# A change to a kernel

A Trainium2 kernel in raw Bass. Each change is traced through the code before it is run; then its result is given, and at the end why.

## The inputs

From the reference program:

~~~python
kernel_name = 'mk_conv_attn_hybrid_d2_conv_nchw768_r4_b6fe8a'
~~~

The reference program's inputs, by name, type and shape:

~~~text
x: float32 [4, 192, 16, 16]
L0_conv_w1: float32 [2, 8, 24, 24]
L0_conv_b1: float32 [2, 8, 24]
L0_conv_w2: float32 [2, 8, 24, 24]
L0_conv_b2: float32 [2, 8, 24]
L1_attn_w_qkv: float32 [192, 576]
L1_attn_b_qkv: float32 [576]
L1_attn_w_proj: float32 [192, 192]
L1_attn_b_proj: float32 [192]
L1_ffn_w_gate: float32 [192, 16]
L1_ffn_expert_bias: float32 [16]
L1_ffn_wg: float32 [16, 192, 384]
L1_ffn_wu: float32 [16, 192, 384]
L1_ffn_wd: float32 [16, 384, 192]
L1_ffn_swg: float32 [192, 384]
L1_ffn_swu: float32 [192, 384]
L1_ffn_swd: float32 [384, 192]
~~~

## The kernel

This version passes the check below. Parts that the changes do not touch are left out, as marked.

~~~python
from contextlib import ExitStack
import numpy as np
import concourse.bass as bass
from concourse import mybir
F32 = mybir.dt.float32
BF16 = mybir.dt.bfloat16
F16 = mybir.dt.float16
F32R = mybir.dt.float32r
I32 = mybir.dt.int32
U32 = mybir.dt.uint32
ALU = mybir.AluOpType
ACT = mybir.ActivationFunctionType
AX = mybir.AxisListType
B, C, H, W = 4, 192, 16, 16
N = H * W
TOK = B * N
NT = TOK // 128
# ... lines 18 to 27 left out
HEADS, HD = 12, 16
QUAD = 4
QUADS = HEADS // QUAD
UNITS = 2 * QUADS
LEAD = 3
SPAN = B * UNITS
SCALE = HD ** -0.5
E, TOPK, FF = 16, 2, 384
# ... lines 36 to 50 left out
SPECTRAL = 2 * 2 * 768 + 3 * N + 4 * C + 3 * B * C + GROUPS * 2 * GC + 2 * GROUPS * B * MODES + B * 2 * C + GROUPS * 129 + 2 * MODES
# ... lines 52 to 57 left out
LOGIT_PARTS = [range(2 * b, 2 * b + 2) for b in range(B)]
# ... lines 59 to 74 left out
def constants():
# ... lines 76 to 79 left out
    forward = np.concatenate([np.cos(angle), -np.sin(angle)], 1) / np.sqrt(N)
    twice = np.where((k2.ravel() == 0) | (k2.ravel() == W // 2), 1.0, 2.0)[:, None]
    real, imag = twice * np.cos(angle).T / np.sqrt(N), -twice * np.sin(angle).T / np.sqrt(N)
    order = np.arange(N).reshape(N // 4, 4).T.ravel()
    inverse = np.zeros((128, 3, N))
# ... lines 85 to 96 left out
    before = (p[:, None] < p[None, :]) * 1.0
    upto = (p[:, None] <= p[None, :]) * 1.0
    g = np.concatenate([before, np.ones((128, 128)), upto[:, :E]], 1)
# ... lines 100 to 102 left out
F_IDENT = F_INV + 3 * N
F_IOTA = F_IDENT + 128
# ... lines 105 to 108 left out
def program(nc, a, out):
    ctx = ExitStack()
    with ctx:
        def sb(name, shape, dt=F32):
            return ctx.enter_context(nc.sbuf_tensor(name, shape, dt))
        def sem(name):
            return ctx.enter_context(nc.semaphore(name))
# ... lines 116 to 120 left out
        ident = table(F_IDENT, F_IOTA)
# ... lines 122 to 125 left out
        before, ones, upto = cb[:, 0:128], cb[:, 128:256], cb[0:E, 256:256 + E]
# ... lines 127 to 143 left out
        inv = carve(3 * N).rearrange("p (k n) -> p k n", k=3)
# ... lines 145 to 156 left out
        wgate = sb("wgate", [128, 3, E])
        carve(0, E * GU + 4 * (GU + DN) + 4 * TILE - 40 * N)
        assert at[0] >= (E - LATE) * GU
        qk_sb = carve(2 * QUADS * 2 * N).rearrange("p (s m n) -> p s m n", s=2 * QUADS, m=2)
        q_shifted = carve(QUADS * N).rearrange("p (s n) -> p s n", s=QUADS)
        negmax = carve(QUADS * 2 * 128).rearrange("p (s q f) -> p s q f", s=QUADS, q=2)
        v_sb = carve(2 * 2 * HEADS * 32).rearrange("p (s k h d) -> p s k h d", s=2, k=2, h=HEADS)
        probs_flat = carve(2 * 8 * N)
        x_base = at[0]
        assert x_base == E * GU + 4 * (GU + DN) + 4 * TILE
        xT = carve(B * 2 * N).rearrange("p (b k n) -> p b k n", b=B, k=2)
# ... lines 168 to 174 left out
        probs = probs_flat.rearrange("p (s h k n) -> p s h k n", s=2, h=QUAD, k=2)
        o_sb = carve(2 * 3 * N).rearrange("p (s j n) -> p s j n", s=2, j=3)
        after_o = at[0]
        by_query = carve(N)
        recip = carve(N // 32)
        v_bias_rows = o_sb[:, 0].rearrange("p j n -> p (j n)")[:, 0:QUADS * 128].rearrange("p (j n) -> p j n", j=QUADS)
        den = carve(N)
# ... lines 182 to 198 left out
        x2T = carve(B * 2 * N, x_base).rearrange("p (b k n) -> p b k n", b=B, k=2)
        xhat2 = xhat
# ... lines 201 to 204 left out
        dense = carve(2 * 2 * N, after_xhat).rearrange("p (s m n) -> p s m n", s=2, m=2)
# ... lines 206 to 217 left out
        top = carve(NT * 8).rearrange("p (t k) -> p t k", t=NT)
# ... lines 219 to 222 left out
        member = carve(NT * E // 2).bitcast(BF16).rearrange("p (t e) -> p t e", t=NT)
# ... lines 224 to 236 left out
        xg = carve(2 * C, x_base + B * 2 * N).rearrange("p (s c) -> p s c", s=2)
# ... lines 238 to 247 left out
        out_T = carve(B * 2 * N).rearrange("p (b k n) -> p b k n", b=B, k=2)
# ... lines 249 to 255 left out
        grid = ctx.enter_context(nc.psum_tensor("grid", [128, QUAD, 512], F32))
        bank = [grid[:, i, :] for i in range(QUAD)] + [ctx.enter_context(nc.psum_tensor(f"bank{i}", [128, 512], F32)) for i in range(QUAD, 8)]
# ... lines 258 to 261 left out
        xT_done xT_ready v_bias_ready v_bias_done out_bias_ready first_done first_ready odd_rows_set dense_done dense_ready v_done v_ready smax_done smax_ready rT_done shift_ready
        st_done exp_ready pv_done by_query_ready recip_ready den_ready norm_ready proj_done attn_ready
        stats2 mv2 refined std2 rstd2 xhat2_ready xhat2_last xhat2_stored x2T_done x2T_ready
        logits_done gap_ready other_ready route member_ready tables_ready rank_done count_done base_done end_done inv_done
# ... lines 266 to 269 left out
        S = {n: sem(n) for n in names}
# ... lines 271 to 276 left out
        def loop_pairs(engine, step):
            with engine.Fori(1, SURE // 2) as i:
                step(2 * i, 0, i)
                step(2 * i + 1, 1, i)
            step(SURE, 0, SURE // 2)
            used = engine.value_load(used_i[0:1, 0:1], min_val=SURE, max_val=TILES)
            with engine.Fori(SURE // 2, PAIRS - 1) as i:
                with engine.If(used > 2 * i + 1):
                    step(2 * i + 1, 1, i)
                    step(2 * i + 2, 0, i + 1)
            with engine.If(used > TILES - 2):
                for t in range(TILES - 2, TILES):
                    step(t, t % 2, t // 2)
        def shared_banks(u):
            return ((2, 3), (0, 1), (6, 7), (0, 2), (1, 3), (0, 2))[u]
        def shared_down_bank(u):
            return bank[(3, 1, 7, 6)[u]]
        def outT_bank(b, k=0):
# ... lines 295 to 300 stand in the diff
        def attend_bank(quad):
            return bank[7 if quad == B * QUADS - 1 else 6]
        def out_bank(b):
            return bank[6 if b == B - 1 else 7]
        def max_bank(n, h):
            return bank[h if n == 0 else RING[(2 * n + h - 2) % 3]]
        def score_banks(n):
            i = 2 if n == SPAN - 2 else 0
            return slice(i, i + 2)
        def dense_quads(p):
            return [m for m in (2 * p + 1, 2 * p + 2) if m < B * QUADS]
        def dense_bank(p, form):
            if p == 0:
                return bank[(5, 6)[form]][:, 0:N]
            return bank[6][:, N:2 * N] if form else bank[7][:, 0:N]
        def wait_spread(engine, m):
            p = (m - 1) // 2
            copies = sum(len(dense_copies(c)) for c in range(p % 2, p + 1, 2))
# ... lines 319 to 324 left out
        def value_bank(b, h):
            if b == 0:
                return bank[RING[h]][:, 0:C]
            return bank[6][:, N:N + C] if h else bank[7][:, 0:C]
# ... lines 329 to 336 left out
        def load_blocks(queue, dst, src, sem, k):
# ... lines 338 to 340 left out
            for r in range(2):
                queue.dma_start(dst[i, :, r, o], block_k[r]).then_inc(sem, 16)
                queue.dma_start(dst[im, :, 1 - r, o], block_k[r]).then_inc(sem, 16)
        @block.sync
        def _(sp):
# ... lines 346 to 351 left out
            sp.dma_start(w2[GC:GC + 1, :, :, :], a["b2"].rearrange("r n o -> r (n o)").rearrange("r (q c) -> q r c", c=GC).unsqueeze(0)).then_inc(S["ld_w2"], 16)
# ... lines 353 to 366 left out
            with nc.allow_non_contiguous_dma(reason="a bias per row"):
                for part in range(2):
                    sp.dma_start(first_bias[0:128:2, part:part + 1], a["b_qkv"][part * C:part * C + 64].unsqueeze(1)).then_inc(S["ld_bias"], 16)
# ... lines 370 to 378 left out
            sp.dma_start(wgate[:, 0, :], a["w_gate"][0:128, :]).then_inc(S["ld_attn"], 16)
            sp.dma_start(wgate[64:128, 1, :], a["w_gate"][128:C, :]).then_inc(S["ld_attn"], 16)
            sp.dma_start(wgate[:, 2, :], a["expert_bias"].partition_broadcast(128)).then_inc(S["ld_attn"], 16)
# ... lines 382 to 436 left out
        def _(pool):
# ... lines 438 to 447 left out
            nc.gpsimd.memset(wgate[:, 1, :], 0.0).then_inc(S["w_zeroed"], 1)
# ... lines 449 to 458 left out
            nc.gpsimd.tensor_tensor(tok_b[:, :, :], tok[:, :, :],
                                    bproj_all[:, :].unsqueeze(1).broadcast_to([128, NT, C]), ALU.add).then_inc(S["tok_b_ready"], 1)
# ... lines 461 to 464 left out
            def store_rows(t):
                pool.dma_start(xhat_rows[128 * t:128 * t + 128, :], xhat2[:, t, :]).then_inc(S["xhat2_stored"], 16)
# ... lines 467 to 471 left out
            for b in range(B - 1):
                tiles = slice(2 * b, 2 * b + 2)
                root = rstd[:, tiles]
                pool.wait_ge(S["mv2"], 2 * b + 2)
                refine(nc.gpsimd.tensor_scalar(spread, meanvar[:, tiles, 1], EPS, None, ALU.add))
# ... lines 477 to 482 left out
                for t in range(2 * b, 2 * b + 2):
                    nc.gpsimd.tensor_scalar(xhat2[:, t, :], tok[:, t, :], meanvar[:, t, 0:1], rstd[:, t:t + 1],
# ... lines 485 to 488 left out
            for i, t in enumerate(LAST):
                pool.wait_ge(S["xhat2_last"], i + 1)
# ... lines 491 to 532 left out
        def _(act):
# ... lines 534 to 541 left out
            for b in range(B):
                act.wait_ge(S["spec_done"], 2 * b + 1)
                act.activation(spec[:, 0:2, b * MODES:(b + 1) * MODES],
                               bank[2 * b][:, 0:2 * MODES].rearrange("p (q m) -> p q m", q=2), ACT.Copy).then_inc(S["spec_act"], 1)
# ... lines 546 to 553 left out
            def token_major(s):
                pair, h = s // 2, s % 2
                act.wait_ge(S["tok_done"], s + 1)
                dst = tok[:, 4 * pair + h:4 * pair + h + 3:2, :].rearrange("p b (g i) -> p b g i", i=3)
                src = bank[s][:, 0:3 * 128].rearrange("p (i b g) -> p b g i", i=3, b=2)
                act.activation(dst, src, ACT.Copy).then_inc(S["tok_ready"], 1)
            def deviations(tiles, mv, std_sem):
                act.wait_ge(S[mv], tiles.stop)
                act.activation(std[:, tiles.start:tiles.stop], meanvar[:, tiles.start:tiles.stop, 1], ACT.Sqrt, bias=eps_col).then_inc(S[std_sem], 1)
            def xT_rows(b):
                act.wait_ge(S["xT_done"], b + 1)
                act.activation(xT[:, b, :, :], bank[4 + b][:, :].rearrange("p (k n) -> p k n", k=2), ACT.Copy).then_inc(S["xT_ready"], 1)
            def first_queries_keys():
                act.wait_ge(S["ld_bias"], 16 * 8)
                act.wait_ge(S["first_done"], 1)
                for part, src in enumerate((bank[4], bank[7])):
                    act.activation(qk_sb[:, 0, part], src[:, 0:N], ACT.Identity, bias=first_bias[:, part:part + 1]).then_inc(S["first_ready"], 1)
            def dense_rows(p):
                act.wait_ge(S["dense_done"], p + 1)
                if p >= 2:
                    wait_spread(act, dense_quads(p - 2)[0])
                for form, m in enumerate(dense_quads(p)):
                    j = m % QUADS
                    act.activation(dense[:, p % 2, form, :], dense_bank(p, form), ACT.Identity, bias=dense_bias[:, j:j + 1]).then_inc(S["dense_ready"], 1)
            def values(b):
                if b == 0:
                    act.wait_ge(S["filled"], FILL_SET)
                act.wait_ge(S["v_done"], b + 1)
                if b >= 2:
                    act.wait_ge(S["pv_done"], QUADS * (b - 1))
                for h in range(2):
# ... lines 585 to 590 stand in the diff
                if u >= 2:
                    act.wait_ge(S["hid_s_ready"], u - 1)
                act.activation(silu_s[u % 2], bank[shared_banks(u)[0]][:, :], ACT.Silu).then_inc(S["silu_s_ready"], 1)
            for s in range(2):
                token_major(s)
            deviations(HALVES[0], "mv_ready", "std_ready")
            for b in range(2):
                xT_rows(b)
            for s in range(2, 4):
                token_major(s)
            deviations(HALVES[1], "mv_ready", "std_ready")
            act.activation(warm, eps_col, ACT.Exp)
            first_queries_keys()
            dense_rows(0)
            values(0)
            dense_rows(1)
            for n in range(SPAN):
                b, u, quad = n // UNITS, n % UNITS, n // 2
# ... lines 609 to 614 stand in the diff
                        xT_rows(c)
                if n in DENSE_AT:
                    dense_rows(DENSE_AT.index(n))
                if n in VALUES_AT:
                    values(b + 1)
                if n in TOKENS_AT:
                    tokens_for_experts(TOKENS_AT.index(n))
            tokens_for_experts(2)
            act.activation(warm, eps_col, ACT.Sqrt)
            deviations(LAST, "mv2", "std2")
            act.activation(warm_silu, eps_col, ACT.Silu)
            tokens_for_experts(3)
            shared_silu(0)
            act.wait_ge(S["gap_ready"], 1)
            act.activation(small[:, 1, :], small[:, 0, :], ACT.Exp).then_inc(S["other_ready"], 1)
            shared_silu(1)
            shared_silu(2)
            def columns(t, p):
# ... lines 633 to 635 left out
                act.activation(xgT[:, p], bank[5][:, 0:256].rearrange("p (k n) -> p k n", k=2), ACT.Copy).then_inc(S["xgT_ready"], 1)
            def expert(t, h):
                return act.value_load(expert_i[0:1, bass.ds(2 * t + h, 1)], min_val=0, max_val=E - 1)
            def down_weights(t, p):
                if not (isinstance(t, int) and t < 2):
                    act.wait_ge(S["down_done"], t - 1)
                for h in range(2):
                    act.activation(w_dn[:, p, h, :], dn_e(expert(t, h)), ACT.Copy).then_inc(S["w_dn_ready"], 1)
# ... lines 644 to 648 left out
            def hidden_columns(t):
# ... lines 650 to 652 left out
                act.activation(hiddenT, bank[4][:, 0:FF], ACT.Copy).then_inc(S["hT_ready"], 1)
# ... lines 654 to 666 left out
            act.activation(w_gu[:, 0, 1, :], gu_e(expert(0, 1)), ACT.Copy).then_inc(S["w_gu_first"], 1)
# ... lines 668 to 676 left out
            act.activation(ended_act, eps_col, ACT.Copy).then_inc(S["loop_act"], 1)
            def first_share(t):
                act.wait_ge(back[t], 16)
                act.activation(y_back[:, t, 0, :], y_back[:, t, 0, :], ACT.Copy, scale=weight[:, t, 0:1]).then_inc(S["share_ready"], 1)
# ... lines 681 to 690 left out
            for b in range(B - 1):
                act.wait_ge(S["outT_done"], b + 1)
                act.activation(out_T[0:CH, b, :, :], outT_bank(b)[0:CH, :].rearrange("p (k n) -> p k n", k=2), ACT.Copy).then_inc(S["outT_ready"], 1)
            act.wait_ge(S["outT_done"], B)
            act.activation(out_T[0:CH, B - 1, 0, :], outT_bank(B - 1)[0:CH, 0:N], ACT.Copy).then_inc(S["outT_ready"], 1)
# ... lines 696 to 698 left out
        def _(dve):
# ... lines 700 to 710 left out
            def negate(w, loaded, count):
                dve.wait_ge(S[loaded], 16 * count)
# ... lines 713 to 722 left out
            for u, (v, dst) in enumerate(spectrum_units()):
# ... lines 724 to 727 left out
                vec.tensor_tensor(dst, v, c, ALU.subtract).then_inc(S["y_ready"], 1)
# ... lines 729 to 739 left out
            def statistics(tiles, sem_stats, sem_mv, ready):
                for t in tiles:
                    ready(t)
                    vec.bn_stats(stats[:, t, :], tok[:, t, :]).then_inc(S[sem_stats], 1)
                for t in tiles:
                    dve.wait_ge(S[sem_stats], t + 1)
                    vec.bn_aggr(meanvar[:, t, :], stats[:, t, :]).then_inc(S[sem_mv], 1)
            def normal(tiles, dst, part, sem_std, sem_rstd, sem_out):
                dve.wait_ge(S[sem_std], part + 1)
                vec.reciprocal(rstd[:, tiles.start:tiles.stop], std[:, tiles.start:tiles.stop]).then_inc(S[sem_rstd], 1)
                dve.wait_ge(S[sem_rstd], part + 1)
                for t in tiles:
                    vec.tensor_scalar(dst[:, t, :], tok[:, t, :], meanvar[:, t, 0:1], rstd[:, t:t + 1],
                                      ALU.subtract, ALU.mult).then_inc(S[sem_out], 1)
            def maxima(n):
# ... lines 755 to 757 left out
                if pair == 0 and g >= QUADS:
                    dve.wait_ge(S["rT_done"], g - QUADS + 1)
                for h in range(2):
                    dve.wait_ge(S["smax_done"], 2 * n + h + 1)
                    vec.tensor_reduce(negmax[:, g % QUADS, :, 64 * pair + 32 * h + SHIFT_ROW],
                                      max_bank(n, h).rearrange("p (q n) -> p q n", q=2), AX.X, ALU.max, negate=True).then_inc(S["smax_ready"], 1)
            def shift_queries(g):
                dve.wait_ge(S["rT_done"], g + 1)
                if g >= QUADS:
                    dve.wait_ge(S["st_done"], 2 * (g - QUADS) + 2)
                vec.tensor_tensor(q_shifted[:, g % QUADS], bank[5][:, 0:N], qk_sb[:, g % (2 * QUADS), 0], ALU.add).then_inc(S["shift_ready"], 1)
            steps = [0]
            def step(instruction):
                steps[0] += 1
                instruction.then_inc(S["route"], 1)
                dve.wait_ge(S["route"], steps[0])
            def per_tile(x, n=E):
                return x.unsqueeze(2).broadcast_to([128, NT, n])
# ... lines 776 to 788 stand in the diff
                dve.wait_ge(S["route"], steps[0])
                step(vec.tensor_copy(top_f[:, sl], top_i[:, sl, 0:TOPK]))
                step(vec.tensor_tensor(chosen[:, sl], iota[:, 0:E].unsqueeze(1).unsqueeze(1).broadcast_to([128, len(tiles), TOPK, E]),
                                       top_f[:, sl].unsqueeze(3).broadcast_to([128, len(tiles), TOPK, E]), ALU.is_equal))
                vec.tensor_tensor(member[:, sl], chosen[:, sl, 0, :], chosen[:, sl, 1, :], ALU.add).then_inc(S["member_ready"], 1)
            def normalise(quad):
                b, j = quad // QUADS, quad % QUADS
                pv = attend_bank(quad)[:, 0:N]
                dve.wait_ge(S["pv_done"], quad + 1)
                vec.transpose(by_query, pv).then_inc(S["by_query_ready"], 1)
                dve.wait_ge(S["by_query_ready"], quad + 1)
                vec.reciprocal(recip, by_query[:, HD::32]).then_inc(S["recip_ready"], 1)
                dve.wait_ge(S["recip_ready"], quad + 1)
                vec.transpose(den, recip.unsqueeze(2).broadcast_to([128, N // 32, 32])).then_inc(S["den_ready"], 1)
                dve.wait_ge(S["den_ready"], quad + 1)
                if b >= 2 and j == 0:
                    dve.wait_ge(S["proj_done"], b - 1)
                vec.tensor_tensor(o_sb[:, b % 2, j], pv, den, ALU.mult).then_inc(S["norm_ready"], 1)
# ... lines 807 to 816 left out
            for half in range(2):
                statistics(HALVES[half], "stats_ready", "mv_ready", lambda t: dve.wait_ge(S["tok_ready"], 2 * (t // 4) + t % 2 + 1))
                if half == 0:
                    add_input(2)
                    dve.wait_ge(S["ld_bias"], 16 * 8)
                    vec.tensor_copy(v_bias_rows, v_bias.unsqueeze(2).broadcast_to([128, QUADS, 128])).then_inc(S["v_bias_ready"], 1)
# ... lines 823 to 832 left out
            for n in range(SPAN):
                b, u = n // UNITS, n % UNITS
                out = [c for c in range(B - 1) if OUT_AT[c] + 1 == n]
                for c in out:
                    add_attention(c)
                    if c == B - 2:
                        statistics_of(c)
                if n % 2 and n + 1 < SPAN:
                    shift_queries((n + 1) // 2)
                if n + LEAD < SPAN:
                    maxima(n + LEAD)
                if n % 2 == 0 and n and n != SPAN - 4:
                    normalise(n // 2 - 1)
                for c in out:
                    if c < B - 2:
                        statistics_of(c)
                if n == LOGITS_AT[0] + 1:
# ... lines 850 to 857 stand in the diff
            for part in range(2, B):
                top_two(part)
            vec.tensor_tensor(small[:, 0, :], top[:, :, 1], top[:, :, 0], ALU.subtract).then_inc(S["gap_ready"], 1)
            def shared_hidden(u):
                dve.wait_ge(S["silu_s_ready"], u + 1)
                dve.wait_ge(S["su_done"], u + 1)
                if u == FC:
                    dve.wait_ge(S["shared_done"], 2)
                vec.tensor_tensor(hid_s[:, u % FC, :], silu_s[u % 2], bank[shared_banks(u)[1]][:, :], ALU.mult).then_inc(S["hid_s_ready"], 1)
            def shared_rows(u):
                dve.wait_ge(S["shared_done"], u + 1)
                vec.tensor_tensor(tok_b[:, 2 * u:2 * u + 2, :], tok[:, 2 * u:2 * u + 2, :],
                                  shared_down_bank(u)[:, 0:2 * C].rearrange("p (h c) -> p h c", h=2), ALU.add).then_inc(S["shared_ready"], 1)
            dve.wait_ge(S["count_done"], 1)
            step(vec.tensor_scalar(over[0:E, :], bank[4][0:E, 256:384], HALF / 2 - 0.5, ROUND * HALF, ALU.add, ALU.add))
            vec.tensor_scalar(padded[0:E, :], over[0:E, :], ROUND * HALF, None, ALU.subtract).then_inc(S["padded_ready"], 1)
            dve.wait_ge(S["base_done"], 1)
            step(vec.tensor_tensor(at_slot, chosen, bank[5][:, 0:NT * E].rearrange("p (t e) -> p t e", t=NT)
                                   .unsqueeze(2).broadcast_to([128, NT, TOPK, E]), ALU.mult))
            step(vec.reduce_sum(slot_f.rearrange("p (t k) -> p t k", t=NT), at_slot, AX.X))
            step(vec.tensor_scalar(slot_round, slot_f, 0.5 - TILE / 2, ROUND * TILE, ALU.add, ALU.add))
            put(vec.tensor_scalar(base_h, slot_round, ROUND * TILE, None, ALU.subtract))
            put(vec.scalar_tensor_tensor(part_h, slot_round, ROUND * TILE, slot_f, ALU.subtract, ALU.subtract))
# ... lines 881 to 883 left out
            step(vec.tensor_tensor(is_tile, first_slot_h.unsqueeze(1).broadcast_to([128, pairs, 32]),
                                   base_h.unsqueeze(2).broadcast_to([128, pairs, 32]), ALU.is_equal))
            vec.tensor_tensor(id_tile, is_tile, pair_id_h.unsqueeze(2).broadcast_to([128, pairs, 32]), ALU.mult).then_inc(S["id_tile_ready"], 1)
            dve.wait_ge(S["route"], steps[0])
            vec.tensor_tensor(is_part, iota_h.unsqueeze(1).broadcast_to([128, pairs, 128]),
                              part_h.unsqueeze(2).broadcast_to([128, pairs, 128]), ALU.is_equal).then_inc(S["is_part_ready"], 1)
# ... lines 890 to 940 left out
            put(vec.tensor_tensor(weight[:, :, 1], small[:, 1, :], weight[:, :, 0], ALU.mult))
# ... lines 942 to 964 left out
            vec.tensor_copy(out_T[0:CH, B - 1, 1, :], outT_bank(B - 1, 1)[0:CH, N:2 * N]).then_inc(S["last_half_ready"], 1)
        @block.tensor
        def _(pe):
            mm, tr = nc.tensor.matmul, nc.tensor.transpose
            pe.wait_ge(S["idle_set"], 1)
            for _ in range(IDLE):
                mm(bank[2 * B - 1][:, 0:512], idle_rows[:, 0:128], idle_rows, start=True, stop=True)
            pe.wait_ge(S["ld_fwd"], 16)
            pe.wait_ge(S["zeroed"], 4)
            for u in range(2 * B):
                b = u // 2
                for y in range(2):
                    if u % 2 == 0:
                        pe.wait_ge(S["folded_ready"], 2 * b + y + 1)
                    for q in range(2):
                        col = y * C + (2 * (u % 2) + q) * GC
                        at_mode = q * MODES + y * (MODES // 2)
                        for r in range(2):
                            last = mm(bank[u][IM * r:IM * r + IM, at_mode:at_mode + MODES // 2], folded[:, b, col:col + IM],
# ... lines 984 to 986 left out
            for v in range(2 * GROUPS):
# ... lines 988 to 994 left out
                mm(bank[4 + v % 4][:, 0:2 * MODES], w1[:, q, :, :], spec[:, q, bp * 2 * MODES:(bp + 1) * 2 * MODES],
# ... lines 996 to 999 left out
            for u, (dst, _) in enumerate(spectrum_units()):
# ... lines 1001 to 1004 left out
                for q in range(GROUPS):
                    if k < 2:
                        m = (2 * pair + k) * MODES
                        last = mm(dst[:, 2 * q * GC:2 * (q + 1) * GC], hid[:, q, m:m + MA], w2[:, q, :, :], start=True, stop=True)
                    else:
                        for bb in range(2):
                            m = (2 * pair + bb) * MODES + MA
                            for r in range(2):
                                last = mm(dst[IM * r:IM * r + MB, bb * C + q * GC:bb * C + (q + 1) * GC], hid[:, q, m:m + MB],
# ... lines 1014 to 1016 left out
            def inverse(z):
# ... lines 1018 to 1021 left out
                for j in range(2):
                    for k in range(3):
                        for bb in range(2):
                            b, rows = 2 * pair + bb, slice(0, 128 if k == 1 else MA)
                            y = y_high[:, b, :] if k == 1 else y_low[0:MA, b, :, k // 2, :]
                            last = mm(bank[4 + z][64 * bb:64 * bb + 64, j * C:(j + 1) * C], inv[rows, k, (2 * jj + j) * 64:(2 * jj + j) * 64 + 64],
                                      y, start=(k == 0), stop=(k == 2))
                last.then_inc(S["img_done"], 1)
            def token_major(s):
# ... lines 1031 to 1034 left out
                for i in range(3):
                    if s == 3 and i == 0:
                        pe.wait_ge(S["out_bias_ready"], 1)
                    last = tr(bank[s][:, 128 * i:128 * i + 128], img[:, pair, 256 * i + 128 * h:256 * i + 128 * h + 128], ident)
                last.then_inc(S["tok_done"], 1)
            def xhat_T(b):
# ... lines 1041 to 1044 left out
                for k in range(2):
                    for h in range(2):
                        last = tr(bank[4 + b][:, 256 * k + 128 * h:256 * k + 128 * h + 128], xhat[:, 2 * b + h, k * (C - 128):k * (C - 128) + 128], ident)
                last.then_inc(S["xT_done"], 1)
            def project_first():
# ... lines 1050 to 1052 left out
                dst = (bank[4][:, 0:N], bank[7][:, 0:N])
                for part in range(2):
                    mm(dst[part], w_first[:, part, :], xT[:, 0, part, :], start=True, stop=False)
                for part in range(2):
                    rows = slice(64 - 64 * part, 128 - 64 * part)
                    last = mm(dst[part], w_first[rows, 2, :], xT[rows, 0, 1 - part, :], start=False, stop=True)
                last.then_inc(S["first_done"], 1)
            values_made, dense_made, rows_made, attended = [0], [0], [0], [0]
            def wait_evicted():
                if values_made[0]:
                    pe.wait_ge(S["v_ready"], 2 * values_made[0])
                if dense_made[0]:
                    pe.wait_ge(S["dense_ready"], dense_made[0])
            def project_pair(p):
# ... lines 1067 to 1075 left out
                for form, m in enumerate(quads):
                    if form and attended[0]:
                        pe.wait_ge(S["norm_ready"], attended[0])
                    mm(dense_bank(p, form), w_d[:, form, m % QUADS].rearrange("p s n -> p (s n)"), xT[:, m // QUADS, form, :], start=True, stop=False)
                for form, m in enumerate(quads):
                    rows = slice(64 - 64 * form, 128 - 64 * form)
                    last = mm(dense_bank(p, form), w_d[rows, 2, m % QUADS].rearrange("p s n -> p (s n)"), xT[rows, m // QUADS, 1 - form, :], start=False, stop=True)
                last.then_inc(S["dense_done"], 1)
                dense_made[0] += len(quads)
            def project_v(b):
# ... lines 1086 to 1092 left out
                for h in range(2):
                    if h and attended[0]:
                        pe.wait_ge(S["norm_ready"], attended[0])
                    mm(value_bank(b, h), xT[:, b, h, 128 * h:128 * h + 128], w_v[:, h, :], start=True, stop=False)
                for h in range(2):
                    rows = slice(64 - 64 * h, 128 - 64 * h)
                    last = mm(value_bank(b, h), xT[rows, b, 1 - h, 128 * h:128 * h + 128], w_v[rows, 2, :], start=False, stop=True)
                last.then_inc(S["v_done"], 1)
                values_made[0] += 1
            def out_bias():
                pe.wait_ge(S["v_bias_ready"], 1)
                pe.wait_ge(S["ld_attn"], 9 * 16)
                for j in range(QUADS):
                    last = mm(bank[3][:, 0:C], v_bias_rows[:, j, :], wproj[:, j, :], start=(j == 0), stop=(j == QUADS - 1))
                last.then_inc(S["v_bias_done"], 1)
            def pair_for_max(n, qh):
# ... lines 1109 to 1118 left out
                for h in range(2):
                    if qh == 0 and 2 * n + h >= 5:
                        pe.wait_ge(S["smax_ready"], 2 * n + h - 2)
                    rows = slice(64 * pair + 32 * h, 64 * pair + 32 * h + 32)
                    last = mm(max_bank(n, h)[:, qh * N:qh * N + N], qk_sb[rows, g % (2 * QUADS), 0, 128 * qh:128 * qh + 128],
# ... lines 1124 to 1126 left out
            def maxima_rows(g):
                pe.wait_ge(S["smax_ready"], 4 * g + 4)
                if g == 0:
                    pe.wait_ge(S["dense_ready"], 2)
                else:
                    pe.wait_ge(S["shift_ready"], g)
                if g == B * QUADS - 1:
                    pe.wait_ge(S["member_ready"], 1)
                rows_made[0] += 1
                for qh in range(2):
                    last = tr(bank[5][:, 128 * qh:128 * qh + 128], negmax[:, g % QUADS, qh, :], ident)
                last.then_inc(S["rT_done"], 1)
            def pair_scores(n, kh):
                g, pair = n // 2, n % 2
                if kh == 0:
                    pe.wait_ge(S["shift_ready"], g + 1)
                    if n == SPAN - 2:
                        pe.wait_ge(S["smax_ready"], 2 * SPAN)
                    elif n == SPAN - 1:
                        pe.wait_ge(S["exp_ready"], n - 1)
                    elif n:
                        pe.wait_ge(S["exp_ready"], n)
                for h in range(2):
                    rows = slice(64 * pair + 32 * h, 64 * pair + 32 * h + 32)
                    last = mm(grid[:, score_banks(n).start + h, kh * N:kh * N + N], qk_sb[rows, g % (2 * QUADS), 1, 128 * kh:128 * kh + 128],
                              q_shifted[rows, g % QUADS, :], start=True, stop=True)
                if kh == 1:
                    last.then_inc(S["st_done"], 1)
            def attend(quad):
                b, j, s = quad // QUADS, quad % QUADS, quad % 2
                pe.wait_ge(S["exp_ready"], 2 * quad + 2)
                wait_evicted()
                attended[0] += 1
                if j == 0:
                    pe.wait_ge(S["v_ready"], 2 * b + 2)
                if quad == B * QUADS - 1:
                    pe.wait_ge(S["attn_ready"], B - 1)
# ... lines 1164 to 1169 stand in the diff
                last.then_inc(S["pv_done"], 1)
            def project_out(b, quads=range(QUADS)):
                pe.wait_ge(S["norm_ready"], QUADS * b + quads.stop)
                if 0 in quads:
                    if b == 0:
                        pe.wait_ge(S["ld_attn"], 9 * 16)
                    else:
                        pe.wait_ge(S["attn_ready"], b)
                    if b >= 1:
                        pe.wait_ge(S["x2T_ready"], 2 if b == B - 1 else 1)
                    wait_evicted()
                for h in range(2):
                    for j in quads:
                        last = mm(out_bank(b)[:, h * C:(h + 1) * C], o_sb[:, b % 2, j, 128 * h:128 * h + 128], wproj[:, j, :],
                                  start=(h == 0 and j == 0), stop=(j == QUADS - 1), skip_group_check=True)
                if QUADS - 1 in quads:
# ... lines 1186 to 1193 stand in the diff
                    wait_evicted()
                    pe.wait_ge(S["attn_ready"], 2 * b + 1)
                elif b == 2:
                    pe.wait_ge(S["shift_ready"], B * QUADS)
                for k in range(2):
# ... lines 1199 to 1224 stand in the diff
                token_major(s)
            for z in range(2, 4):
                inverse(z)
            out_bias()
            for b in range(2):
                xhat_T(b)
            for s in range(2, 4):
                token_major(s)
            project_first()
            project_pair(0)
            project_v(0)
            for qh in range(2):
                pair_for_max(0, qh)
            for qh in range(2):
                pair_for_max(1, qh)
            project_pair(1)
            maxima_rows(0)
            for qh in range(2):
                pair_for_max(2, qh)
            for n in range(SPAN):
                b, u = n // UNITS, n % UNITS
                for part in range(2):
                    pair_scores(n, part)
                for part in range(2 if n + LEAD < SPAN else 0):
                    pair_for_max(n + LEAD, part)
                if n == 0:
                    for c in range(2, B):
                        xhat_T(c)
# ... lines 1253 to 1263 stand in the diff
                if n in VALUES_AT:
                    project_v(b + 1)
                if n in DENSE_AT:
                    project_pair(DENSE_AT.index(n))
                if n in TOKENS_AT:
                    tokens_for_experts(TOKENS_AT.index(n))
                if n == LOGITS_AT[0]:
                    gate_logits(0)
            def shared_gate_up(u, images=range(2), phases=range(2)):
                half, f = u // FC, u % FC
                cols = slice(N * images.start, N * images.stop)
                batch = slice(2 * half + images.start, 2 * half + images.stop)
                if 0 in phases:
                    for m in range(2):
                        mm(bank[shared_banks(u)[m]][:, cols], shared_gu[:, m * FF + 128 * f:m * FF + 128 * f + 128],
                           x2T[:, batch, m, :], start=True, stop=False)
                if 1 in phases:
                    for m in range(2):
                        rows = slice(64 - 64 * m, 128 - 64 * m)
                        last = mm(bank[shared_banks(u)[m]][:, cols], shared_gu[rows, 2 * FF + 128 * f:2 * FF + 128 * f + 128],
                                  x2T[rows, batch, 1 - m, :], start=False, stop=True)
                        if images.stop == 2:
                            last.then_inc(S["su_done" if m else "sg_done"], 1)
            def shared_down(u, parts=range(FC)):
                for f in parts:
                    for h in range(2):
                        t = 2 * u + h
                        last = mm(shared_down_bank(u)[:, h * C:(h + 1) * C], hid_s[:, f, 128 * (t % 4):128 * (t % 4) + 128],
# ... lines 1292 to 1303 stand in the diff
                       start=False, stop=False, skip_group_check=True)
            def base():
                pe.wait_ge(S["padded_ready"], 1)
                rank = bank[5][:, 0:NT * E].rearrange("p (t e) -> p t e", t=NT)
                mm(rank, padded[0:E, :], before[0:E, 0:E].unsqueeze(1).broadcast_to([E, NT, E]), start=False, stop=True,
                   skip_group_check=True).then_inc(S["base_done"], 1)
                mm(bank[4][0:E, 384:448], upto, padded[0:E, 0:64], start=True, stop=True).then_inc(S["end_done"], 1)
            def slot_tokens():
                pe.wait_ge(S["is_part_ready"], 1)
                pe.wait_ge(S["id_tile_ready"], 1)
                for s in range(NT * TOPK):
                    last = mm(bank[5][:, 128:160], is_part[:, s, :], id_tile[:, s, :], start=(s == 0), stop=(s == NT * TOPK - 1))
                last.then_inc(S["inv_done"], 1)
            def keep_busy(n):
                for _ in range(n):
                    mm(bank[0][:, 0:512].rearrange("p (a n) -> p a n", a=4), ones, ones.unsqueeze(1).broadcast_to([128, 4, 128]), start=True, stop=True)
            def tile_experts():
                pe.wait_ge(S["ended_ready"], 1)
                mm(bank[4][0:1, 448:512], ones[0:E, 0:1], ended[0:E, :], start=True, stop=True).then_inc(S["experts_done"], 1)
            pe.wait_ge(S["ld_shared"], 5 * 16)
            pe.wait_ge(S["ld_attn"], 9 * 16)
            first, second = range(0, 1), range(1, 2)
            attend(3 * B - 1)
            tokens_for_experts(2)
            project_out(B - 1, range(0, 2))
            project_out(B - 1, range(2, 3))
# ... lines 1330 to 1340 stand in the diff
            pe.wait_ge(S["attn_ready"], B)
            shared_gate_up(2, first)
            slot_tokens()
            tile_experts()
            shared_gate_up(2, second)
            low, high = range(0, FC - 1), range(FC - 1, FC)
            pe.wait_ge(S["hid_s_ready"], FC - 1)
            for u in range(NT // 4):
                shared_down(u, low)
            pe.wait_ge(S["ld_gu"], LD_GU)
            pe.wait_ge(S["ld_dn"], LD_DN)
            pe.wait_ge(S["expert_ready"], 1)
            pe.wait_ge(S["slot_pair_ready"], 1)
            def tokens_T(t, p, half):
                pe.wait_ge(gathered[p], 16 * half + 16)
                if not (isinstance(t, int) and t < 1):
                    pe.wait_ge(S["xgT_ready"], t)
                tr(bank[5][:, 0:128], xg[:, p, 0:128], ident)
                tr(bank[5][:, 128:256], xg[:, p, C - 128:C], ident).then_inc(S["xg_done"], 1)
            def gate_up_low(t, p):
# ... lines 1361 to 1363 left out
                elif isinstance(t, int) and t < 2:
# ... lines 1365 to 1369 left out
                for m in range(2):
                    for h in range(2):
                        mm(bank[2 * m + p][HALF * h:HALF * h + HALF, 0:FF], xgT[:, p, m, HALF * h:HALF * h + HALF],
                           w_gu[:, p, h, m * FF:(m + 1) * FF], start=True, stop=False)
            def gate_up_tail(p):
                for m in range(2):
                    rows = slice(64 - 64 * m, 128 - 64 * m)
                    for h in range(2):
                        last = mm(bank[2 * m + p][HALF * h:HALF * h + HALF, 0:FF], xgT[rows, p, 1 - m, HALF * h:HALF * h + HALF],
                                  w_gu[rows, p, h, 2 * FF:], start=False, stop=True)
                last.then_inc(S["gate_up_done"], 1)
            def hidden_T(t, p):
# ... lines 1382 to 1384 left out
                for f in range(FC):
                    last = tr(bank[4][:, 128 * f:128 * f + 128], hidden[:, p, 128 * f:128 * f + 128], ident)
                last.then_inc(S["hT_done"], 1)
            def down(t, p):
# ... lines 1389 to 1392 left out
                for f in range(FC):
                    for h in range(2):
                        last = mm(bank[6][HALF * h:HALF * h + HALF, 0:C], hiddenT[:, 128 * f + HALF * h:128 * f + HALF * h + HALF],
# ... lines 1396 to 1424 left out
            def out_columns(b, rows_of, begins):
                for k in range(2):
                    for h in range(2):
                        last = mm(outT_bank(b, k)[0:CH, 256 * k + 128 * h:256 * k + 128 * h + 128], rows_of(2 * b + h)[:, k * CH:(k + 1) * CH], ident,
                                  is_transpose=True, start=(begins and h == 0 and (k == 0 or b == B - 1)), stop=not begins, skip_group_check=True)
# ... lines 1430 to 1460 left out
    arrays.update(tables_f32=tables[0], tables_bf16=tables[1])
# ... lines 1462 to 1465 left out
~~~

## The check

Each version is built for the chip and then run in the instruction-level simulator with its race detector on. The run must end, and the outputs must be finite and agree with the reference within bounds. A version can fail by a data race, a semaphore race, a deadlock, NaN or inf, wrong values, a read of memory that it has not written, or a refusal by the build. The simulator fills memory that was never written with NaN and refuses most reads of bytes that still belong to an earlier tile. The race detector takes semaphore waits and drains, with what follows from them, as order. Queue order serves between TensorE's matmuls and transposes, except in the row-tile case below; on another engine it does not order a compute instruction's write after an earlier compute instruction's read, whatever the distance. It also counts as data races, when nothing orders them, two engines on one PSUM bank and 32-partition quadrant, reads included; two matmuls from different row tiles of one tiling mode into one bank and quadrant; and two Pool instructions in which different Q7 cores both read or both write the same 16 partitions, the cores being counted from each operand's start partition. A wait on an engine's compute instruction covers its earlier compute instructions. Most reads of SBUF or PSUM bytes last written under another tensor's name are refused, padding included.

## Change 1, to the kernel above

~~~diff
--- before.py
+++ after.py
@@ -295,6 +295,8 @@
             return bank[2] if b == B - 1 and k else bank[(4, 5, 1, 3)[b]]
         def x2T_bank(b):
             return bank[7 if b < 2 else 5]
+        def last_x2T_bank(h):
+            return bank[(5, 1)[h]]
         def logit_bank(part):
             return (bank[5][:, 256:256 + NT * E], bank[4][:, 0:NT * E], bank[4][:, 0:NT * E],
                     bank[7][:, 0:NT * E])[part].rearrange("p (t e) -> p t e", t=NT)
@@ -585,6 +587,11 @@
                     act.activation(v_sb[:, b % 2, h, :, 0:HD], value_bank(b, h).rearrange("p (h d) -> p h d", d=HD), ACT.Copy).then_inc(S["v_ready"], 1)
             def tokens_for_experts(b):
                 act.wait_ge(S["x2T_done"], b + 1)
+                if b == B - 1:
+                    for h in range(2):
+                        act.wait_ge(S["x2T_done"], b + h + 1)
+                        act.activation(x2T[:, b, :, 128 * h:128 * h + 128], last_x2T_bank(h)[:, 0:256].rearrange("p (k n) -> p k n", k=2), ACT.Copy).then_inc(S["x2T_ready"], 1)
+                    return
                 act.activation(x2T[:, b, :, :], x2T_bank(b)[:, :].rearrange("p (k n) -> p k n", k=2), ACT.Copy).then_inc(S["x2T_ready"], 1)
             def shared_silu(u):
                 act.wait_ge(S["sg_done"], u + 1)
@@ -609,6 +616,10 @@
                 act.wait_ge(S["st_done"], n + 1)
                 if quad >= 2:
                     act.wait_ge(S["pv_done"], quad - 1)
+                if n == SPAN - 1:
+                    for kh in range(2):
+                        act.activation(probs[:, quad % 2, 2:4, kh, :], grid[:, score_banks(n), kh * N:kh * N + N], ACT.Exp, scale=SCALE).then_inc(S["exp_ready"], 1)
+                    break
                 act.activation(probs[:, quad % 2, 2 * (n % 2):2 * (n % 2) + 2, :, :].rearrange("p h k n -> p h (k n)"), grid[:, score_banks(n), :], ACT.Exp, scale=SCALE).then_inc(S["exp_ready"], 1)
                 if n == 0:
                     for c in range(2, B):
@@ -776,13 +787,16 @@
             def put(instruction):
                 steps[0] += 1
                 instruction.then_inc(S["route"], 1)
+            def largest(part):
+                dve.wait_ge(S["logits_done"], part + 1)
+                for t in LOGIT_PARTS[part]:
+                    put(vec.max(top[:, t, :], logit_bank(part)[:, t, :]))
             def top_two(part):
                 tiles = LOGIT_PARTS[part]
                 sl = slice(tiles.start, tiles.stop)
                 logits = logit_bank(part)
-                dve.wait_ge(S["logits_done"], part + 1)
-                for t in tiles:
-                    put(vec.max(top[:, t, :], logits[:, t, :]))
+                if part != 1:
+                    largest(part)
                 for t in tiles:
                     dve.wait_ge(S["route"], steps[0] - len(tiles) + 1)
                     put(vec.max_index(top_i[:, t, :], top[:, t, :], logits[:, t, :]))
@@ -850,8 +864,9 @@
                     top_two(0)
                 if n == SPAN - 3:
                     normalise(n // 2 - 1)
-                    top_two(1)
+            largest(1)
             normalise(3 * B - 1)
+            top_two(1)
             add_attention(B - 1)
             statistics_of(B - 1)
             normal(LAST, xhat2, 0, "std2", "rstd2", "xhat2_last")
@@ -1164,6 +1179,8 @@
                 elif quad:
                     pe.wait_ge(S["norm_ready"], quad)
                 for kh in range(2):
+                    if kh and quad == B * QUADS - 1:
+                        pe.wait_ge(S["exp_ready"], SPAN + 1)
                     for h in range(QUAD):
                         last = mm(attend_bank(quad)[32 * h:32 * h + 32, 0:N], v_sb[:, b % 2, kh, QUAD * j + h, :], probs[:, s, h, kh, :],
                                   start=(kh == 0), stop=(kh == 1))
@@ -1186,8 +1203,13 @@
                     last.then_inc(S["proj_done"], 1)
             def tokens_for_experts(b):
                 if b == B - 1:
-                    pe.wait_ge(S["xhat2_last"], 2)
                     pe.wait_ge(S["x2T_ready"], b)
+                    for h in range(2):
+                        pe.wait_ge(S["xhat2_last"], h + 1)
+                        for k in range(2):
+                            last = tr(last_x2T_bank(h)[:, 128 * k:128 * k + 128], xhat2[:, 2 * b + h, k * (C - 128):k * (C - 128) + 128], ident)
+                        last.then_inc(S["x2T_done"], 1)
+                    return
                 else:
                     pe.wait_ge(S["xhat2_ready"], 2 * b + 2)
                 if b < 2:
@@ -1199,26 +1221,28 @@
                     for h in range(2):
                         last = tr(x2T_bank(b)[:, 256 * k + 128 * h:256 * k + 128 * h + 128], xhat2[:, 2 * b + h, k * (C - 128):k * (C - 128) + 128], ident)
                 last.then_inc(S["x2T_done"], 1)
-            def gate_logits(part):
+            def gate_logits(part, sides=range(2)):
                 tiles = LOGIT_PARTS[part]
                 dst = logit_bank(part)
-                pe.wait_ge(S["x2T_ready"], tiles.stop // 2)
-                if part == 0:
-                    wait_evicted()
-                    pe.wait_ge(S["shift_ready"], rows_made[0])
-                elif part == 1:
-                    pe.wait_ge(S["smax_ready"], 2 * SPAN)
-                elif part == 2:
-                    pe.wait_ge(S["member_ready"], 2)
-                else:
-                    pe.wait_ge(S["norm_ready"], B * QUADS)
-                mm(dst[:, tiles.start:tiles.stop, :], ident, wgate[:, 2, :].unsqueeze(1).broadcast_to([128, len(tiles), E]),
-                   start=True, stop=False, skip_group_check=True)
-                for t in tiles:
+                if 0 in sides:
+                    if part == 0:
+                        wait_evicted()
+                        pe.wait_ge(S["shift_ready"], rows_made[0])
+                    elif part == 1:
+                        pe.wait_ge(S["smax_ready"], 2 * SPAN)
+                    elif part == 2:
+                        pe.wait_ge(S["member_ready"], 2)
+                    else:
+                        pe.wait_ge(S["norm_ready"], B * QUADS)
+                    mm(dst[:, tiles.start:tiles.stop, :], ident, wgate[:, 2, :].unsqueeze(1).broadcast_to([128, len(tiles), E]),
+                       start=True, stop=False, skip_group_check=True)
+                for t in tiles[sides.start:sides.stop]:
+                    pe.wait_ge(S["x2T_ready"], t // 2 + 1 + (t == NT - 1))
                     for k in range(2):
                         last = mm(dst[:, t, :], x2T[:, t // 2, k, 128 * (t % 2):128 * (t % 2) + 128], wgate[:, k, :],
                                   start=False, stop=(k == 1), skip_group_check=True)
-                last.then_inc(S["logits_done"], 1)
+                if sides.stop == 2:
+                    last.then_inc(S["logits_done"], 1)
             for z in range(2):
                 inverse(z)
             for s in range(2):
@@ -1253,11 +1277,12 @@
                 if n % 2 and n + 1 < SPAN:
                     maxima_rows((n + 1) // 2)
                 if n == LOGITS_AT[1]:
-                    gate_logits(1)
+                    gate_logits(1, range(0, 1))
                 if n % 2 == 0 and n and n != SPAN - 2:
                     attend(n // 2 - 1)
                 if n == SPAN - 1:
                     attend(n // 2 - 1)
+                    gate_logits(1, range(1, 2))
                 for c in range(B - 1):
                     if n == OUT_AT[c]:
                         project_out(c)
@@ -1292,12 +1317,14 @@
                                   shared_dn[:, f * C:(f + 1) * C], start=(f == 0 and h == 0), stop=(f == FC - 1), skip_group_check=True)
                 if parts.stop == FC:
                     last.then_inc(S["shared_done"], 1)
-            def rank_and_count():
-                pe.wait_ge(S["member_ready"], len(LOGIT_PARTS))
+            def count(tiles):
+                pe.wait_ge(S["member_ready"], tiles.stop // 2)
+                for t in tiles:
+                    last = mm(bank[4][0:E, 256:384], member[:, t, :], ones, start=(t == 0), stop=(t == NT - 1))
+                if tiles.stop == NT:
+                    last.then_inc(S["count_done"], 1)
+            def rank_all():
                 rank = bank[5][:, 0:NT * E].rearrange("p (t e) -> p t e", t=NT)
-                for t in range(NT):
-                    last = mm(bank[4][0:E, 256:384], member[:, t, :], ones, start=(t == 0), stop=(t == NT - 1))
-                last.then_inc(S["count_done"], 1)
                 mm(rank, before, member, start=True, stop=False, skip_group_check=True)
                 for t in range(NT - 1):
                     mm(rank[:, t + 1:, :], ones, member[:, t:t + 1, :].broadcast_to([128, NT - 1 - t, E]),
@@ -1330,11 +1357,12 @@
             shared_gate_up(0, first)
             gate_logits(2)
             tokens_for_experts(3)
-            keep_busy(3)
+            keep_busy(1)
             gate_logits(3)
+            count(range(0, NT - 2))
             shared_gate_up(0, second, range(0, 1))
-            keep_busy(2)
-            rank_and_count()
+            count(range(NT - 2, NT))
+            rank_all()
             shared_gate_up(0, second, range(1, 2))
             base()
             shared_gate_up(1)
~~~

### Trace

1. Hunks in order.
 - `last_x2T_bank(h)`: new, bank 5 or bank 1.
 - ACT `tokens_for_experts(3)`: two half copies into `x2T`; `x2T_ready` ends at 5 instead of 4.
 - ACT span loop, n = 23: one exponential becomes two, by `kh`, then `break`; `exp_ready` ends at 25.
 - DVE `largest(part)` is split out of `top_two`; part 1's maxima move behind the loop, and its `top_two` behind `normalise(11)`.
 - PE `attend(11)`: extra wait before `kh` = 1.
 - PE `tokens_for_experts(3)`: per-half waits, banks 5 and 1, two `x2T_done` increments.
 - PE `gate_logits`: `sides`, with the `x2T_ready` wait moved to each token tile.
 - PE loop: `gate_logits(1)` in two pieces.
 - `rank_and_count` becomes `count` and `rank_all`; `keep_busy(3)` becomes `keep_busy(1)` and `keep_busy(2)` goes.

2. Constants: B=4, QUADS=3, UNITS=6, SPAN=24, NT=8, N=256, FC=3 (FF/128). HEADS/QUAD gives 3.

3. `x2T_done`: b=0,1,2 give 1,2,3; the last image gives 4 after half 0 and 5 after half 1. ACT waits `b + 1` = 4, then `b + h + 1` = 4 and 5. `x2T_ready` is 3 before and 4, 5 after. The PE wait `t // 2 + 1 + (t == NT - 1)` runs: tiles 0,1 → 1; 2,3 → 2; 4,5 → 3; 6 → 4; 7 → 5. Each value names the copy that wrote that tile's columns. `project_out(3)` waits for 2, still reached earlier. A left-out line could wait on `x2T_ready`; none is printed, so nothing rests on it.

4. Shapes: the destination `x2T[:, 3, :, 128h:128h+128]` is [128,2,128]; the source 256 columns with k=2 is [128,2,128]. PE puts k at `128 * k`, matching the source order. Input `xhat2[:, 6+h, 64k:64k+128]` is the old operand. Transposes write fp32 to PSUM and ACT reads it, legal for both.

5. Is bank 1 free when half 1 is transposed? Its last printed user is score 23 (`score_banks(23)` = 0:2), read by both ACT exponentials. PE passes `exp_ready` ≥ `SPAN + 1` = 25 inside `attend(11)` before reaching `tokens_for_experts(3)`. The maxima are covered by `smax_ready` 48, waited at n=22. `shared_gate_up(0)` uses banks 2 and 3. Next writer of bank 1 is `shared_gate_up(1)`, behind `gate_logits(3)`'s wait for `x2T_ready` 5. Closed.

6. Is bank 5 free for half 0? `x2T_ready` ≥ 3 covers image 2's copy from bank 5; that image had waited `shift_ready` 12. Part 0's logits at columns 256:384 were read before `member_ready` 1, waited in `maxima_rows(11)`. The next write, `rank_all`, follows the wait for `x2T_ready` 5. While ACT reads bank 5, PE writes bank 1, then 0, 7, 4 and 2/3. No collision by bank.

7. `xhat2_last` reaches 1 after tile 6 and 2 after tile 7 in `normal(LAST, ...)`, so `h + 1` names the right tile.

8. The split exponential. `probs[:, 1, 2:4, kh, :]` is [128,2,256]; `grid[:, 0:2, kh*N:kh*N+N]` is [128,2,256]. `exp_ready` after n=22 is 23, then 24 for kh=0, 25 for kh=1. `attend(11)` waits `2 * quad + 2` = 24, so all four heads' kh=0 columns stand (heads 0,1 from n=22). Then 25 before kh=1. Slot 1 was last read by quad 9, and ACT waits `pv_done` ≥ 10. PE reads kh=0 while ACT writes kh=1: disjoint bytes. `pair_scores(23)` waits 22, unaffected.

9. Does `break` skip needed work at n=23? `values(b + 1)` there would be image 4, nonexistent. Image 1's tokens precede `gate_logits(1)` on PE: that function formerly waited `x2T_ready` 2 at `LOGITS_AT[1]` ≤ 23, before the same trip's `TOKENS_AT` test, so `TOKENS_AT[1]` < 23. The dense projections feed scores up to n=23 and their maxima, made at n ≤ 20. Nothing is left to skip.

10. Part 1's two pieces. `range(2,4)[0:1]` is tile 2, `[1:2]` is tile 3. Side 0 issues the bias matmul with `start=True`, covering both tiles' columns; side 1 adds with `start=False`. The Trainium skill's PSUM page says another `first_mm` in the same bank and quadrant would clear the first group's bits. Does anything start in bank 4 between? Scores use banks 0–3, `maxima_rows` 5, `attend` 6 or 7, `project_out` 7 or 6, image 2's tokens 5; all maxima are finished by `smax_ready` 48. None starts there. `logits_done` increments only with `sides.stop == 2`, so it reaches 2 at side 1.

11. The bias matmul now precedes the `x2T_ready` wait. What did the wait protect? Part 0: bank 5, guarded by `wait_evicted()` and `shift_ready`. Part 1: `smax_ready` 48. Part 2: `member_ready` 2, after DVE's reads of part 1. Part 3: bank 7, guarded by `norm_ready` 12; image 2's residual read by `attn_ready` 3 in `attend(11)`. Operands `ident` and `wgate[:, 2]` came with loads; `ld_attn` 9*16 was waited in `out_bias`. Nothing depended on the old position.

12. DVE counts. `largest(1)` makes two `put`s; `normalise(11)` uses its own semaphores and changes no `steps`. With S steps then, `top_two(1)` waits S-1 before the first `max_index`, S before the second: exactly the matching maxima. For other parts `largest` runs inside, as before. `top` and `chosen` had to outlive `normalise` already, since `gap_ready` and `at_slot` read them later.

13. Is there a cycle? DVE blocks in `largest(1)` on `logits_done` 2; PE gives that at n=23 after `attend(10)`, which needs no later DVE result. `normalise(11)` then needs `pv_done` 12 from `attend(11)`, whose waits are ACT's exponentials, those of `wait_evicted()`, met already in `attend(10)`, and `attn_ready` 3 from inside DVE's loop. `gate_logits(2)` needs `member_ready` 2 from `top_two(1)`, reached with only `pv_done` 12. `add_attention(3)` needs image 3's projection, before `gate_logits(2)`. No cycle.

14. `count(range(0, 6))` waits `member_ready` 3. Bank 4 held part 2's logits; the third member increment follows DVE's reads of them, so PE's write in quadrant 0 collides with no read. Part 3 is read from bank 7. The group starts at t=0, stops at t=7, and only banks 2/3 are written between. The second call waits 4 and increments `count_done` once. `rank_all` follows that wait, so all of `member` stands. ACT's `shared_silu(0)` needs `sg_done` 1, later on PE, while `top_two(3)` does not need ACT past the half copies. No hang.

15. Fewer `keep_busy` matmuls alter only bank 0 garbage; order came from no count of them.

16. Ranking: no fault found. The riskiest new access is the half-1 transpose into bank 1 against ACT's second exponential from it; `pe.wait_ge(S["exp_ready"], SPAN + 1)` closes it. Residual risk lies in left-out waits on `x2T_ready` or `exp_ready`. The forecast is a pass.

Verdict before the run: it passes the check (chance of passing: 88 in 100).

### Result

The version passed the check. It also gave the right result on a Trainium2 chip.

## Why change 1 passed

A near version failed with a data race:

~~~text
PsumBankConflict: PSUM bank conflict (core 0): Activation READ(bank5) and the earlier PE WRITE(bank5) both use PSUM bank 5, partitions 0-31, and nothing orders them: the earlier instruction is PE instruction #620 and engine Activation is only synchronized with PE instructions through #618.
Prior Instruction I-3344 :  PE Matmult out=[dt.float32@bank5_set+384:[[512, 128], [1, 128]]] in=[dt.float32@cf_set:[[337, 128], [1, 128]], dt.float32@main_set+34072:[[37856, 128], [1, 128]]] start_tensor_calc=True stop_tensor_calc=True is_transpose=True tile_size=(128, 128) tile_position=(0, 0)  update:S[x2T_done]++1
[cut]
~~~

From that version to this one:

~~~diff
--- before.py
+++ after.py
@@ -296,4 +296,6 @@
         def x2T_bank(b):
             return bank[7 if b < 2 else 5]
+        def last_x2T_bank(h):
+            return bank[(5, 1)[h]]
         def logit_bank(part):
             return (bank[5][:, 256:256 + NT * E], bank[4][:, 0:NT * E], bank[4][:, 0:NT * E],
@@ -589,5 +591,5 @@
                     for h in range(2):
                         act.wait_ge(S["x2T_done"], b + h + 1)
-                        act.activation(x2T[:, b, :, 128 * h:128 * h + 128], x2T_bank(b)[:, 256 * h:256 * h + 256].rearrange("p (k n) -> p k n", k=2), ACT.Copy).then_inc(S["x2T_ready"], 1)
+                        act.activation(x2T[:, b, :, 128 * h:128 * h + 128], last_x2T_bank(h)[:, 0:256].rearrange("p (k n) -> p k n", k=2), ACT.Copy).then_inc(S["x2T_ready"], 1)
                     return
                 act.activation(x2T[:, b, :, :], x2T_bank(b)[:, :].rearrange("p (k n) -> p k n", k=2), ACT.Copy).then_inc(S["x2T_ready"], 1)
@@ -1206,5 +1208,5 @@
                         pe.wait_ge(S["xhat2_last"], h + 1)
                         for k in range(2):
-                            last = tr(x2T_bank(b)[:, 256 * h + 128 * k:256 * h + 128 * k + 128], xhat2[:, 2 * b + h, k * (C - 128):k * (C - 128) + 128], ident)
+                            last = tr(last_x2T_bank(h)[:, 128 * k:128 * k + 128], xhat2[:, 2 * b + h, k * (C - 128):k * (C - 128) + 128], ident)
                         last.then_inc(S["x2T_done"], 1)
                     return
~~~

The tightest place is the last image's pipelining: ACT copies half 0 out of PSUM as soon as `x2T_done` is 4, while PE is free to go on to half 1's transposes. PE's only wait between the halves is `pe.wait_ge(S["xhat2_last"], h + 1)`, a DVE semaphore, so nothing makes PE wait for ACT's copy. What keeps it right is `return bank[(5, 1)[h]]`, which puts the two halves in different banks.

The near version put both at `256 * h` in `x2T_bank(b)`, bank 5. Its message names PE #620, a transpose to `bank5_set+384` with `update:S[x2T_done]++1`: 256·1 + 128·1, half 1 with k = 1. ACT was synchronized only through #618, likely half 0's last transpose. The blamed read is ACT's half-0 copy, since the half-1 copy waits for #620's own increment of `x2T_done`. The columns were disjoint. The check's rule, two engines on one PSUM bank and quadrant, decides it. The Trainium skill's PSUM page says the same collision raises an error on trn2, disjoint columns included.

Bank 1 is free by then: `pe.wait_ge(S["exp_ready"], SPAN + 1)` in `attend(11)` waits for both final exponentials. Bank 5 is next written by `rank_all`, after `gate_logits(3)` has waited for `x2T_ready` 5.

The trace in hindsight. Step 6 decided it: its list of PE's writes after half 0 begins with bank 1, which is the separation the near version lacked. Its words "While ACT reads bank 5" are too wide for the end of that list: the writes to banks 4 and 2/3 there come after `gate_logits(3)` has waited for `x2T_ready` 5, when ACT's half copies are over. Step 5 closes bank 1 with `exp_ready` 25. Step 16 ranks the bank 1 transpose as the riskiest access, while the neighbour's failure was in bank 5; both were closed. Steps 3 and 16 left open unseen waits on `x2T_ready` or `exp_ready`; the simulator pass settles that doubt for the check, and the separate chip run gave the right result. Step 9 inferred the position of `TOKENS_AT[1]` without its printed value, from the passing kernel not deadlocking.

To carry over. When a PSUM hand-over between TensorE and another engine is split into halves so that one half is read while the next is written, check that the halves lie in different banks, since disjoint columns of one bank and quadrant still conflict.
